# A change to a kernel

A Trainium2 kernel in raw Bass. Each change is traced through the code before it is run; then its result is given, and at the end why.

## The inputs

From the reference program:

~~~python
kernel_name = 'mk_early_fusion_d2_tok_img512_r4_8cd5a3'
~~~

The reference program's inputs, by name, type and shape:

~~~text
x: float32 [16, 112, 112, 3]
txt: float32 [16, 77, 128]
L0_tok_conv_w: float32 [16, 16, 15, 128]
L0_tok_conv_b: float32 [128]
L0_tok_gamma: float32 [128]
L0_tok_beta: float32 [128]
L0_tok_dense_w: float32 [128, 128]
L0_tok_dense_b: float32 [128]
L0_attn_in_proj_w: float32 [384, 128]
L0_attn_in_proj_b: float32 [384]
L0_attn_out_proj_w: float32 [128, 128]
L0_attn_out_proj_b: float32 [128]
L0_attn_t: float32 [8]
L0_ffn_Wr: float32 [128, 4]
L0_ffn_br: float32 [4]
L0_ffn_Wgate: float32 [4, 128, 4]
L0_ffn_bgate: float32 [4, 4]
L0_ffn_W1: float32 [16, 128, 512]
L0_ffn_W3: float32 [16, 128, 512]
L0_ffn_W2: float32 [16, 512, 128]
L1_attn_Wx0: float32 [128, 1280]
L1_attn_Wh0: float32 [256, 1280]
L1_attn_b0: float32 [1280]
L1_attn_Wx1: float32 [256, 1280]
L1_attn_Wh1: float32 [256, 1280]
L1_attn_b1: float32 [1280]
L1_attn_Wfc: float32 [256, 128]
L1_attn_bfc: float32 [128]
L1_ffn_W1: float32 [8, 128, 256]
L1_ffn_b1: float32 [8, 256]
L1_ffn_W2: float32 [8, 256, 128]
L1_ffn_b2: float32 [8, 128]
L1_ffn_Wg: float32 [128, 8]
L1_ffn_bg: float32 [8]
~~~

## The kernel

This version passes the check below. Parts that the changes do not touch are left out, as marked.

~~~python
import math
from contextlib import ExitStack
import concourse.bass as bass
from concourse import mybir
F32 = mybir.dt.float32
F32R = mybir.dt.float32r
BF16 = mybir.dt.bfloat16
F16 = mybir.dt.float16
I32 = mybir.dt.int32
ALU = mybir.AluOpType
ACT = mybir.ActivationFunctionType
AX = mybir.AxisListType.X
P = 128
BATCH, SIDE, COLORS = 16, 112, 3
# ... lines 15 to 21 left out
NBLK = 4
BLK = TOKENS // NBLK
TILES = TOKENS // SEQ
D = 128
# ... lines 26 to 50 left out
H_SCALE = 1024.0
W_SCALE = 64.0
ROUND = 4
LAG = 3
HID_SCALE = 4.0
# ... lines 56 to 68 left out
F_ROW = 2 * F0
X1_LOADS = (0, 1, 3, 7, 12, 17, NT1)
CONV_B, GAMMA, BETA, DENSE_B, OUT_B, FC_B, QKV_B = 0, 1, 2, 3, 4, 5, 6
# ... lines 72 to 81 left out
def build(nc, taps_in, patches_in, txt_in, cols_in, const_in, dense_in, qkvw_in, outw_in, heads_in, w0_in,
# ... lines 83 to 87 left out
    with ExitStack() as ctx:
        SBUF_AT, SBUF_END = 16512, 229344
        top = [SBUF_AT]
        def sb(name, shape, dt=F32, at=None):
            here = top[0] if at is None else at
            size = math.prod(shape[1:]) * (2 if dt == F16 else 4)
# ... lines 94 to 96 left out
            return nc.alloc_sbuf_tensor_at(name, shape, dt, offset=here)
        sems = {}
        def sg(name):
            if name not in sems:
                sems[name] = ctx.enter_context(nc.semaphore(name))
            return sems[name]
# ... lines 103 to 109 left out
        bank = [b[:, :] for b in low_banks] + [quad[:, i, :] for i in range(4)]
# ... lines 111 to 115 left out
        eps = sb("eps", [P, 3])
        half_mean = sb("half_mean", [P, 2, 32])
        spread_row = sb("spread_row", [P, 2, P])
        warm = sb("warm", [P, 1])
        one = sb("one", [P, 1])
# ... lines 121 to 139 left out
        sq = view(NBLK * BLK).rearrange("p (u n) -> p u n", u=NBLK)
# ... lines 141 to 273 left out
        def link(dve, ins):
            steps[0] += 1
            ins.then_inc(sg("dve_step"), 1)
            dve.wait_ge(sg("dve_step"), steps[0])
        def col(i):
            return cols[:, i:i + 1]
        def blk(t, j):
            return t[:, j * BLK:(j + 1) * BLK]
        def split3(eng, acc, aH, aL, bH, bL, start, stop):
            eng.matmul(acc, aH, bH, start=start, stop=False, skip_group_check=True)
            eng.matmul(acc, aH, bL, start=False, stop=False, skip_group_check=True)
            return eng.matmul(acc, aL, bH, start=False, stop=stop, skip_group_check=True)
        SPREAD_ROWS = 5 + 3 * NBLK
        AGAIN = {"tok": 0, "ln1": 0, "ln2": 0, "ln3": 0, "ln4": 1}
        STAGES = {"tok": 1, "ln1": 2, "ln2": 3, "ln3": 4, "ln4": 5}
        NORM = {"tok": 0, "ln1": 2, "ln2": 2 + NBLK, "ln3": 2 + 2 * NBLK, "ln4": 2 + 3 * NBLK}
        def normed(eng, tag, blocks=NBLK):
            eng.wait_ge(sg("normed"), NORM[tag] + AGAIN[tag] + blocks)
        def norm_pe(pe, tag, src, banks, wait, between=lambda: None):
            n = len(src)
            for j in range(n):
                wait(pe, j)
                pe.matmul(banks[j][:, 0:src[j].shape[1]], mean_mat[:, :], src[j], start=True, stop=True
                          ).then_inc(sg("mean"), 1)
            pe.wait_ge(sg("spread_row"), SPREAD_ROWS)
            for j in range(n):
                variance_of(pe, tag, j, src[j].shape[1] // 2, banks[n])
            between()
            pe.wait_ge(sg("inverted"), STAGES[tag] + AGAIN[tag])
            for j in range(n):
                scale_of(pe, j, src[j].shape[1] // 2, banks[j])
        def variance_of(pe, tag, j, width, out):
            pe.wait_ge(sg("squared"), NORM[tag] + j + 1)
            for h in range(2):
                ins = pe.matmul(out[32 * j:32 * j + 32, 0:width], half_mean[:, h, :],
                                sq[:, j, h * width:(h + 1) * width], start=h == 0, stop=h == 1)
            ins.then_inc(sg("variance"), 1)
        def scale_of(pe, j, width, out):
            part = slice(32 * j, 32 * j + 32)
            for h in range(2):
                ins = pe.matmul(out[:, h * width:(h + 1) * width], spread_row[part, h, :],
                                sq[part, 0, 0:width], start=True, stop=True)
            ins.then_inc(sg("scale_ps"), 1)
# ... lines 317 to 331 stand in the diff
                dve.wait_ge(sg("mean"), NORM[tag] + j + 1)
# ... lines 333 to 341 stand in the diff
                dve.tensor_tensor(dst[j], dst[j], banks[j][:, 0:src[j].shape[1]], ALU.mult).then_inc(sg("normed"), 1)
        xn_blocks = [blk(xn, j) for j in range(NBLK)]
        st_blocks = [blk(stream, j) for j in range(NBLK)]
        conv_blocks = [conv[:, j * EBLK:(j + 1) * EBLK] for j in range(2)]
        emb_blocks = [emb[:, j * EBLK:(j + 1) * EBLK] for j in range(2)]
        PARTS = (slice(0, RCH // 2), slice(RCH // 2, RCH))
        EARLY = 6
        W_FETCHES = [len(range(u, E0, EARLY)) for u in range(EARLY)]
        NUMBERS = 6 + PICKS
        def number(at, n, parts=P):
            return numbers[0:parts, at:at + n]
        def w_raw(e):
            if e >= 2 * EARLY:
                return late_raw[:, e - 2 * EARLY, :]
            at = E0 - EARLY + e % EARLY
            return w0s[:, at * 2 * W0:(at + 1) * 2 * W0].bitcast(F32)
        def w_half(e, s):
            return w0s[:, (2 * e + s) * W0:(2 * e + s + 1) * W0]
        LOW_POOL = (0, 1, 2, 6, 7, 8, 9)
        SCALED_LATER = EARLY + 2
        LATE = range(2 * EARLY, E0)
        LOW_DVE = (3, 4, 5, 10, 11, *LATE)
        def w_done(eng, e):
            if e in LOW_POOL:
                eng.wait_ge(sg("w_low"), LOW_POOL.index(e) + 1)
            else:
                eng.wait_ge(sg("w_low_dve"), LOW_DVE.index(e) + 1)
        def w_high(act, e, part=slice(0, W0), last=True):
            act.wait_ge(sg(f"fetched{e % EARLY}"), 16 * (e // EARLY + 1))
            if e >= E0 - EARLY:
                w_done(act, e - (E0 - 2 * EARLY))
            ins = act.activation(w_half(e, 0)[:, part], w_raw(e)[:, part], ACT.Copy, scale=W_SCALE)
            if last:
                ins.then_inc(sg("w_high"), 1)
            if e in LOW_POOL and e != SCALED_LATER:
                w_scaled(act, e)
        def w_scaled(act, e):
            act.activation(w_raw(e), w_raw(e), ACT.Copy, scale=W_SCALE).then_inc(sg("w_scaled"), 1)
        def w_low_pool(pool, e):
            pool.wait_ge(sg("w_scaled"), LOW_POOL.index(e) + 1)
            pool.tensor_tensor(w_half(e, 1), w_raw(e), w_half(e, 0), ALU.subtract).then_inc(sg("w_low"), 1)
        def w_low_dve(dve, e, part=slice(0, W0), last=True):
            dve.wait_ge(sg("w_high"), e + 1)
            ins = dve.scalar_tensor_tensor(out=w_half(e, 1)[:, part], in0=w_raw(e)[:, part], scalar=W_SCALE,
                                           in1=w_half(e, 0)[:, part], op0=ALU.mult, op1=ALU.subtract)
# ... lines 387 to 402 left out
        def tok_pool(pool):
            pool.memset(mean_mat[:, :], 1.0 / D).then_inc(sg("filled"), 1)
            pool.memset(eps[:, 0:1], 1e-3).then_inc(sg("filled"), 1)
            pool.memset(eps[:, 1:2], 1e-5).then_inc(sg("filled"), 1)
# ... lines 407 to 410 left out
            pool.memset(one[:, :], 1.0).then_inc(sg("filled"), 1)
            pool.memset(warm[:, :], 0.0).then_inc(sg("filled"), 1)
            pool.memset(eps[:, 2:3], 1e-5 / H_SCALE ** 2).then_inc(sg("filled"), 1)
# ... lines 414 to 452 left out
        def distance_bias(dve):
# ... lines 454 to 460 left out
            dve.reciprocal(slope[:, 3, :], slope[:, 2, :]).then_inc(sg("slope"), 1)
# ... lines 462 to 540 left out
        def att_pe(pe):
# ... lines 542 to 546 left out
            def step(m, u):
                project, weigh = here(m, 0, BATCH - 1), here(m, 3, BATCH + 2)
                w = (u - 3) % ROUND
                if here(m, 1, BATCH):
# ... lines 551 to 554 left out
                    for h in range(HEADS):
                        a, j = divmod(h, HALF)
                        rows = slice(PAD * j, PAD * (j + 1))
# ... lines 558 to 597 left out
        def att_act(act):
            norm_act(act, "ln1", [xn_blocks[j] for j in WORDS_FIRST], bank, 1)
            act.activation(warm[:, :], warm[:, :], ACT.Exp)
            for e in range(3, EARLY):
                w_high(act, e)
            def step(m, u):
# ... lines 604 to 615 left out
                if here(m, 0, BATCH - 1):
# ... lines 617 to 619 left out
                    for w in range(4):
                        ins = act.activation(qk[:, u % 2, w, :], bank[0][:, w * SEQ:(w + 1) * SEQ], ACT.Identity,
                                             bias=col(QKV_B + w))
                    ins.then_inc(sg("qk"), 1)
                if here(m, 3, BATCH + 2):
                    act.wait_ge(sg("heads_ps"), m - 2)
                    settle(act)
                    for a in range(2):
                        ins = act.activation(at_image(headsT[:, a], m - 3), bank[1][:, a * SEQ:(a + 1) * SEQ],
                                             ACT.Identity, bias=col(QKV_B + 4 + a))
# ... lines 630 to 633 left out
        def att_dve(dve):
            norm_dve(dve, "ln1", [st_blocks[j] for j in WORDS_FIRST], [xn_blocks[j] for j in WORDS_FIRST], bank)
            dve.wait_ge(sg("decay"), 1)
            def step(m, u):
# ... lines 638 to 653 left out
                if here(m, 2, BATCH + 1):
# ... lines 655 to 658 left out
                    dve.reciprocal(srec[:, v, :], ssum[:, v, :]).then_inc(sg("srec"), 1)
# ... lines 660 to 688 left out
        LN3_BANK, LN3_ROWS = [bank[4 + j] for j in range(NBLK)], bank[0]
        LN3 = NORM["ln3"]
        HALF_BLK = BLK // 2
        FIRST = slice(0, 4)
        FIRST_COLS, REST_COLS = slice(0, FIRST.stop * BATCH), slice(FIRST.stop * BATCH, BLK)
# ... lines 694 to 704 left out
        REC_PARTS = ((slice(0, IF), W_SCALE / 2), (slice(IF, GP), W_SCALE))
# ... lines 706 to 716 left out
        def third(r):
            return slice(r * W0 // LATE_EVERY, (r + 1) * W0 // LATE_EVERY)
# ... lines 719 to 731 left out
        def ffn_sp(sp):
# ... lines 733 to 750 left out
            for w in range(7):
                if w == 0:
                    sp.wait_ge(sg("inverted"), STAGES["ln2"])
# ... lines 754 to 790 left out
        def ffn_pe(pe):
# ... lines 792 to 894 left out
            def centre_pe(j, ready, part=slice(0, BLK)):
                pe.wait_ge(sg("routed"), ready)
                return pe.matmul(LN3_BANK[j][:, part], centre, st_blocks[j][:, part], start=True, stop=True)
            pe.wait_ge(sg("bias"), 1)
            for t in range(TILES):
                j = t // QUARTER
                if t == 3 * QUARTER:
                    variance_of(pe, "ln3", 0, HALF_BLK, LN3_ROWS)
                    variance_of(pe, "ln3", 1, HALF_BLK, LN3_ROWS)
# ... lines 904 to 909 left out
            centre_pe(NBLK - 1, NBLK, slice(0, HALF_BLK))
            centre_pe(NBLK - 1, NBLK + 1, slice(HALF_BLK, BLK)).then_inc(sg("mean"), 1)
            variance_of(pe, "ln3", NBLK - 2, HALF_BLK, LN3_ROWS)
            variance_of(pe, "ln3", NBLK - 1, HALF_BLK, LN3_ROWS)
            pe.wait_ge(sg("inverted"), STAGES["ln3"])
            pe.wait_ge(sg("centred"), LN3 + 1)
            pe.matmul(LN3_BANK[0][:, FIRST_COLS], spread_row[0:32, 0, :], sq[0:32, 0, FIRST_COLS], start=True, stop=True
                      ).then_inc(sg("scale_ps"), 1)
        def rest_of_scales(pe):
            pe.wait_ge(sg("inverted"), STAGES["ln3"] + 1)
            pe.wait_ge(sg("normed"), LN3 + 1)
            pe.matmul(LN3_BANK[0][:, FIRST.stop * BATCH:HALF_BLK], spread_row[0:32, 0, :],
                      sq[0:32, 0, FIRST.stop * BATCH:HALF_BLK], start=True, stop=True)
            pe.matmul(LN3_BANK[0][:, HALF_BLK:BLK], spread_row[0:32, 1, :], sq[0:32, 0, 0:HALF_BLK], start=True, stop=True
                      ).then_inc(sg("scale_ps"), 1)
            for j in range(1, NBLK):
                pe.wait_ge(sg("centred"), LN3 + j + 1)
                scale_of(pe, j, HALF_BLK, LN3_BANK[j])
        def ffn_act(act):
# ... lines 929 to 932 left out
            for j in range(NBLK):
                act.wait_ge(sg("rows_ps"), j + 1)
                act.activation(x16[:, j * QUARTER:(j + 1) * QUARTER, 0, :],
                               bank[ROWS_BANK[j]][0:SEQ, :].rearrange("p (t d) -> p t d", t=QUARTER), ACT.Copy,
                               scale=H_SCALE).then_inc(sg("x16_high"), 1)
# ... lines 938 to 940 left out
            act.activation(warm[:, :], warm[:, :], ACT.Silu)
            for t in range(TILES):
                if t % HOT_TILES == 0:
                    act.wait_ge(sg("one_hots"), tile_hot_at(t // HOT_TILES))
                hot = tile_hot[:, t * PICKS:(t + 1) * PICKS, :].rearrange("p k n -> p (k n)")
                act.activation(hot, hot, ACT.Copy, scale=number(N_TOK + t, 1, SEQ)).then_inc(sg("tile_hot"), 1)
            def turned(i):
                act.wait_ge(sg("xT_ps"), i + 1)
                if i >= 4:
                    act.wait_ge(sg("up_ps"), i - 3)
                act.activation(xT[:, i % 4, :], T_bank, ACT.Copy).then_inc(sg("xT"), 1)
            def high(i):
                act.wait_ge(sg("turned_ps0"), BATCH + i + 1)
                if i >= 2:
                    act.wait_ge(sg("y_ps"), i - 1)
                act.activation(hidT[:, i % 2, 0, :], hidT_bank[i % 2], ACT.Copy).then_inc(sg("hid_high"), 1)
            turned(0)
            for i in range(NT + 1):
                if 0 < i and i + PE_AHEAD < NT:
                    turned(i + PE_AHEAD)
                if i < NT:
                    act.wait_ge(sg("gate_ps"), i + 1)
                    if i >= 2:
                        act.wait_ge(sg("gated"), i - 1)
                    act.activation(silu[:, i % 2, :], gate_bank(i), ACT.Silu, scale=1.0 / (H_SCALE * W_SCALE)
                                   ).then_inc(sg("silu"), 1)
                if i == 0:
                    for ahead in range(1, PE_AHEAD + 1):
                        turned(ahead)
                if i >= 1:
                    high(i - 1)
                if late_tile(i) is not None:
                    e, r = late_tile(i)
                    w_high(act, e, third(r), r == LATE_EVERY - 1)
                if rec_tile(i) is not None:
                    w, r = rec_tile(i)
                    if r == 0:
                        if w == 0:
                            act.wait_ge(sg("w_low_dve"), len(LOW_DVE))
                        act.wait_ge(sg("rec_in"), 16 * (w + 1))
                    part, scale = REC_PARTS[r]
                    ins = act.activation(rec_w[:, w, 0, part], rec_raw[:, part], ACT.Copy, scale=scale)
                    if r == 1:
                        ins.then_inc(sg("rec_high"), 1)
            def centred(j):
                act.wait_ge(sg("mean"), LN3 + j + 1)
# ... lines 987 to 993 stand in the diff
                    act.wait_ge(sg(name), value)
                act.activation(mixed[:, t, :], y_all[:, t, 0, :], ACT.Copy, scale=share[:, t:t + 1]
                               ).then_inc(sg("mix0"), 1)
                if t > 2 * QUARTER and t % QUARTER == 1:
                    centred(t // QUARTER - 2)
# ... lines 999 to 1006 stand in the diff
            by_tile = rank.rearrange("p (t i) k -> p t i k", t=TILES)
            code4 = code.rearrange("p (t g e) -> p t g e", t=TILES, g=GROUPS)
            dve.memset(taken[:, EW:EW + E0], 0.0)
            dve.memset(tiles_of, 0.0)
            w_low_dve(dve, LOW_DVE[3])
            dve.wait_ge(sg("route_in"), 32)
            dve.wait_ge(sg("route_pe"), AFTER["logits"])
            link(dve, dve.tensor_tensor(logit0.rearrange("p (t i) k -> p t (i k)", t=TILES),
                                   bank[0][0:SEQ, 0:TILES * 20].rearrange("p (t i) -> p t i", t=TILES),
                                   route_b.rearrange("p (z i) -> p z i", z=1).broadcast_to([SEQ, TILES, 20]),
                                   ALU.add))
            near = beat[:, 0:3 * n_soft].rearrange("p (n k) -> p n k", k=3)
            far = beat[:, 3 * n_soft:5 * n_soft].rearrange("p (n k) -> p n k", k=2)
            ends_beat = beat[:, 5 * n_soft:6 * n_soft]
            dve.tensor_tensor(near, logit0[:, :, 1:4], logit0[:, :, 0:3], ALU.is_gt)
            dve.tensor_tensor(far, logit0[:, :, 2:4], logit0[:, :, 0:2], ALU.is_gt)
            link(dve, dve.tensor_tensor(ends_beat, logit0[:, :, 3], logit0[:, :, 0], ALU.is_gt))
            order = number(N_COUNT, 4, SEQ).rearrange("p (z k) -> p z k", z=1).broadcast_to([SEQ, n_soft, 4])
            dve.tensor_tensor(rank[:, :, 0:3], near, order[:, :, 0:3], ALU.add)
            link(dve, dve.tensor_scalar(rank[:, :, 3], near[:, :, 2], -1.0, 3.0, ALU.mult, ALU.add))
            link(dve, dve.tensor_tensor(rank[:, :, 1:3], rank[:, :, 1:3], near[:, :, 0:2], ALU.subtract))
            link(dve, dve.tensor_tensor(rank[:, :, 0:2], rank[:, :, 0:2], far, ALU.add))
            link(dve, dve.tensor_tensor(rank[:, :, 2:4], rank[:, :, 2:4], far, ALU.subtract))
            dve.tensor_tensor(rank[:, :, 0], rank[:, :, 0], ends_beat, ALU.add)
            link(dve, dve.tensor_tensor(rank[:, :, 3], rank[:, :, 3], ends_beat, ALU.subtract))
            def per_group(v):
                return v.rearrange("p t (g z) -> p t g z", z=1).broadcast_to([SEQ, TILES, GROUPS, 4])
            def groups(v):
                return v.rearrange("p (t i) k -> p t i k", t=TILES)
            def by_expert(v):
                return v.rearrange("p (t g e) -> p t g e", t=TILES, g=GROUPS)
            link(dve, dve.tensor_scalar(second, rank, 2.0, None, ALU.is_lt))
            dve.tensor_tensor(by_expert(taken[:, 0:EW]), per_group(groups(second)[:, :, 0, :]),
                              groups(second)[:, :, 1:, :], ALU.mult).then_inc(sg("route_dve"), 1)
            four = groups(pick)[:, :, 0, :]
            link(dve, dve.tensor_scalar(four, by_tile[:, :, 0, :], 4.0, None, ALU.mult))
            link(dve, dve.tensor_tensor(code4, per_group(four), by_tile[:, :, 1:, :], ALU.add))
            link(dve, dve.tensor_reduce(top_p[:, 0, :], logit0, AX, ALU.max))
            dve.tensor_tensor(prob, logit0, spread(top_p[:, 0, :]), ALU.subtract).then_inc(sg("route_dve"), 1)
            def rows_low(j):
                dve.wait_ge(sg("x16_high"), j + 1)
                dve.scalar_tensor_tensor(out=x16[:, j * QUARTER:(j + 1) * QUARTER, 1, :],
                                         in0=bank[ROWS_BANK[j]][0:SEQ, :].rearrange("p (t d) -> p t d", t=QUARTER),
                                         scalar=H_SCALE, in1=x16[:, j * QUARTER:(j + 1) * QUARTER, 0, :],
# ... lines 1051 to 1075 left out
            def one_hots(hot, a, t0, n, width):
                wanted = place16[:, a, :].rearrange("p (k t z) -> p t k z", k=PICKS, z=1)[:, t0:t0 + n]
                counted = count16[0:SEQ, 0:width].rearrange("p (a b n) -> p a b n", a=1, b=1)
                dve.tensor_tensor(hot[:, t0 * PICKS:(t0 + n) * PICKS, :].rearrange("p (t k) n -> p t k n", k=PICKS),
                                  counted.broadcast_to([SEQ, n, PICKS, width]),
                                  wanted.broadcast_to([SEQ, n, PICKS, width]), ALU.is_equal
# ... lines 1082 to 1114 left out
            link(dve, dve.reciprocal(top_p[:, 1, :], top_p[:, 0, :]))
# ... lines 1116 to 1119 left out
        def shares(dve, n):
# ... lines 1121 to 1137 left out
            elif n == 4:
                link(dve, dve.reciprocal(top_p[:, 1, :], top_p[:, 0, :]))
# ... lines 1140 to 1169 left out
        def ffn_dve(dve):
# ... lines 1171 to 1182 left out
            for i in range(NT + DOWN_LAG):
                if i < NT:
# ... lines 1185 to 1188 left out
                    dve.scalar_tensor_tensor(out=hid[:, i % 2, :], in0=up_bank(i),
                                             scalar=HID_SCALE / (H_SCALE * W_SCALE), in1=silu[:, i % 2, :],
# ... lines 1191 to 1198 left out
                if rec_tile(i - 3) is not None:
                    w, r = rec_tile(i - 3)
                    dve.wait_ge(sg("rec_high"), w + 1)
                    part, scale = REC_PARTS[r]
                    ins = dve.scalar_tensor_tensor(out=rec_w[:, w, 1, part], in0=rec_raw[:, part], scalar=scale,
                                                   in1=rec_w[:, w, 0, part], op0=ALU.mult, op1=ALU.subtract)
# ... lines 1205 to 1210 left out
            dve.tensor_tensor(centre, ident, mean_mat[:, :], ALU.subtract).then_inc(sg("bias"), 1)
# ... lines 1212 to 1228 left out
            add_rows(dve, st_blocks[NBLK - 1][:, 0:HALF_BLK], bank[MIX_BANK[NBLK - 1]][:, 0:HALF_BLK], NBLK)
            add_rows(dve, st_blocks[NBLK - 1][:, HALF_BLK:BLK], bank[1][:, 0:HALF_BLK], NBLK + 1)
# ... lines 1231 to 1234 left out
        def biases(dve):
# ... lines 1236 to 1242 left out
            for step in range(PAIR):
                for part, scale in ((slice(0, 2 * KH), H_SCALE * W_SCALE / 2), (slice(2 * KH, GCH), H_SCALE * W_SCALE)):
                    ins = dve.tensor_scalar(
                        bias_sel[0:96, :].rearrange("p (m s b) -> p m s b", m=GCH, s=PAIR)[:, part, step, :],
                        const[0:96, C_SEL:C_SEL + GW].rearrange("p (m b) -> p m b", m=GCH)[:, part],
                        scale, None, ALU.mult)
                ins.then_inc(sg("bias"), 1)
        BEHIND = 2 * PAIR
        FC_BANK = (2, 3, 0, 1)
        LN4_BANKS = [bank[i] for i in (*FC_BANK, 4)]
# ... lines 1253 to 1255 left out
        FC_PARTS = [(j, slice(0, BLK)) for j in range(NBLK - 1)]
        FC_OUT = [bank[b] for b in (*FC_BANK, 6)]
        FC_PARTS += [(NBLK - 1, slice(0, SPLIT * BATCH - (NBLK - 1) * BLK)),
                     (NBLK - 1, slice(SPLIT * BATCH - (NBLK - 1) * BLK, BLK))]
# ... lines 1260 to 1272 left out
        def rec_sp(sp):
# ... lines 1274 to 1280 left out
            for u in range(2):
                half = slice(u * E1 // 2, (u + 1) * E1 // 2)
                sp.dma_start(f_raw[:, half, :], f_in[half].rearrange("e p n -> p e n")).then_inc(sg("f_in"), 16)
        def rec_pool(pool):
            normed(pool, "ln3", 1)
            def load(t, q):
                if here(t, 2 * PAIR, SEQ):
                    pool.wait_ge(sg("pre_y0"), t - 3)
                if isinstance(t, int) and t in (FIRST.stop, FIRST.stop + PAIR):
                    normed(pool, "ln3", 2 if t == FIRST.stop else NBLK + 1)
# ... lines 1291 to 1316 left out
        def f_high(act, e):
            act.activation(fw[:, e * F_ROW:e * F_ROW + F0], f_raw[:, e, :], ACT.Copy, scale=W_SCALE
                           ).then_inc(sg("f_high"), 1)
        def connected(act, n):
            j, part = FC_PARTS[n]
# ... lines 1322 to 1324 left out
            act.activation(fc_sb[:, j % 2, part], FC_OUT[n][:, part], ACT.Identity, bias=col(FC_B),
                           scale=1.0 / H_SCALE).then_inc(sg("fc_sb"), 1)
        def add_connected(dve, n):
            j, part = FC_PARTS[n]
            dve.wait_ge(sg("fc_sb"), n + 1)
            dve.tensor_tensor(st_blocks[j][:, part], st_blocks[j][:, part], fc_sb[:, j % 2, part], ALU.add
                              ).then_inc(sg("recurred"), 1)
        def centre1_pe(pe, j):
            pe.wait_ge(sg("centre1"), 1)
            pe.wait_ge(sg("recurred"), j + 1 if j < NBLK - 1 else len(FC_PARTS))
            pe.matmul(LN4_BANKS[j][:, 0:BLK], centre1, st_blocks[j], start=True, stop=True).then_inc(sg("mean"), 1)
        def rec_pe(pe):
            pe.wait_ge(sg("bias"), PAIR + 1)
# ... lines 1338 to 1343 left out
            def high_weights(l, q, w, operand, first, which):
                for m in which:
                    mm = pe.matmul(chunk_at(l, q, m, first, operand.shape[1]), rec_w[:, w, 0, m * P:(m + 1) * P], operand,
                                   start=False, stop=False, skip_group_check=True)
                return mm
            def low_weights(l, q, w, operand, first, which):
                for m in which:
                    mm = pe.matmul(chunk_at(l, q, m, first, operand.shape[1])[:, :, 0, :],
# ... lines 1352 to 1367 left out
            def own(l, n, u, states):
# ... lines 1369 to 1373 left out
                for part in (SOONER, LATER):
                    for k in range(KH):
                        mm = high_weights(l, q, w + k, states[k], odd, part)
# ... lines 1377 to 1385 left out
            def connect(n, k):
                j, part = FC_PARTS[n]
                if k == 0:
                    pe.wait_ge(sg("fcw_in"), 16)
                    pe.wait_ge(sg("hist"), (j * BLK + part.stop + BATCH - 1) // BATCH)
                    pe.wait_ge(sg("sum_x0"), 2 * (SEQ - 2 if j < 2 else SEQ))
                    pe.wait_ge(sg("sum_y0"), SEQ - 2 if j < 2 else SEQ)
                mm = pe.matmul(FC_OUT[n][:, part], fc_w[:, k, :],
                               blk(hist_k[:, k].rearrange("p t b -> p (t b)"), j)[:, part],
# ... lines 1395 to 1404 left out
            def both(t, u):
# ... lines 1406 to 1423 left out
                if here(t, PAIR, SEQ + 1):
                    if odd == 0:
                        if isinstance(t, int) and t in (PAIR, 2 * PAIR):
                            normed(pe, "ln3", t + 1)
# ... lines 1428 to 1435 left out
                            if isinstance(t, int) and t == PAIR + 1:
                                mm.then_inc(sg(name), 1)
                if here(t, BEHIND + 1, SEQ + BEHIND - 1):
                    own_rest(1, t - BEHIND, u, states1)
                for j, k in FC_AFTER.get(t, ()) if isinstance(t, int) else ():
                    connect(j, k)
            wave(pe, both)
            centre1_pe(pe, 0)
            for k in range(KH):
                connect(NBLK, k)
        UNSCALE = 1.0 / (H_SCALE * W_SCALE)
        def rec_act(act):
            act.activation(warm[:, :], warm[:, :], ACT.Sigmoid)
            def gates_x(l, n):
                act.wait_ge(sg(f"sum_x{l}"), n * 2)
                act.activation(gates[:, l, 0:3 * SW], pre[:, l, 0:3 * SW], ACT.Tanh, scale=UNSCALE
                               ).then_inc(sg(f"gates{l}"), 1)
            def gate_out(l, n):
                act.wait_ge(sg(f"sum_y{l}"), n)
                act.activation(gates[:, l, OUT:OUT + SW], pre[:, l, 3 * SW:4 * SW], ACT.Sigmoid, scale=UNSCALE
                               ).then_inc(sg(f"tanh_c{l}"), 1)
            def memory(l, n):
                act.activation(gates[:, l, MEM:MEM + SW], pre[:, l, 4 * SW:5 * SW], ACT.Tanh, scale=UNSCALE
                               ).then_inc(sg(f"tanh_c{l}"), 1)
            def cell_of(l, n):
                act.wait_ge(sg(f"cell{l}"), n)
                act.activation(tanh_c[:, l], gates[:, l, CELL:CELL + SW], ACT.Tanh, scale=0.5)
            def both(t, u):
                for l, n, there in ((0, t + 1, here(t, 0, SEQ - 1)),
                                    (1, t - BEHIND + 1, here(t, BEHIND, SEQ + BEHIND - 1))):
                    if there:
                        gates_x(l, n)
                        cell_of(l, n)
                        gate_out(l, n)
                        memory(l, n)
                if isinstance(t, int) and t == SEQ:
                    act.wait_ge(sg("fg_in"), 48)
                    act.activation(b2[:, :, 0, :], b2_row, ACT.Copy, scale=HID_SCALE * W_SCALE
                                   ).then_inc(sg("f_high"), 1)
                if isinstance(t, int) and t == SEQ + 1:
                    act.wait_ge(sg("f_in"), 32)
                    f_high(act, 0)
                if isinstance(t, int) and t in (SEQ + 2, SEQ + 3):
# ... lines 1479 to 1485 stand in the diff
            def apply(n):
                j, cols_of = (0, FIRST_COLS) if n == 0 else (0, REST_COLS) if n == 1 else (n - 1, slice(0, BLK))
                dve.wait_ge(sg("centred"), LN3 + j + 1)
                dve.wait_ge(sg("scale_ps"), LN3 + n + 1)
                dve.tensor_tensor(xn_blocks[j][:, cols_of], xn_blocks[j][:, cols_of], LN3_BANK[j][:, cols_of], ALU.mult
                                  ).then_inc(sg("normed"), 1)
# ... lines 1492 to 1502 stand in the diff
                if name == "y":
                    dve.wait_ge(sg(f"pre_y{l}"), n)
                else:
                    dve.wait_ge(sg(f"pre_x{l}"), n * 2 - 1 if name == "a" else n * 2)
                dve.tensor_reduce(pre[:, l, first * BATCH:(first + count) * BATCH].rearrange("p (m b) -> p m b", b=BATCH),
                                  src[:, 0:count * 64].rearrange(
                                      "p (m s g b) -> p s m b g", m=count, s=PAIR, g=2)[:, u % PAIR], AX, ALU.add
                                  ).then_inc(sg(f"sum_y{l}" if name == "y" else f"sum_x{l}"), 1)
            def products(l, n):
                dve.wait_ge(sg(f"gates{l}"), n)
                dve.scalar_tensor_tensor(out=prod[:, l], in0=gates[:, l, 0:2 * SW], scalar=1.0,
                                         in1=gates[:, l, CAND:CAND + 2 * SW], op0=ALU.add, op1=ALU.mult
                                         ).then_inc(sg(f"part{l}"), 1)
            def new_cell(l, n):
                dve.wait_ge(sg(f"part{l}"), n * 3 - 2)
                dve.scalar_tensor_tensor(out=gates[:, l, CELL:CELL + SW], in0=prod[:, l, SW:2 * SW], scalar=0.5,
                                         in1=prod[:, l, 0:SW], op0=ALU.mult, op1=ALU.add
                                         ).then_inc(sg(f"cell{l}"), 1)
            def pair_of(l, u):
                return hpair1[:, u % 2] if l else hpair0[:, u // PAIR, :, u % PAIR]
            def new_state(l, n, u):
                if l == 1 and isinstance(n, int) and n > SEQ - 6:
                    dve.wait_ge(sg("hist"), n - 4)
                dve.wait_ge(sg(f"tanh_c{l}"), 2 * n - 1)
                dve.scalar_tensor_tensor(out=out_h[:, l], in0=gates[:, l, OUT:OUT + SW], scalar=H_SCALE,
                                         in1=tanh_c[:, l], op0=ALU.mult, op1=ALU.mult).then_inc(sg(f"part{l}"), 1)
            def store_state(l, n, u):
                dve.wait_ge(sg(f"part{l}"), n * 3 - 1)
                dve.wait_ge(sg(f"tanh_c{l}"), 2 * n)
                high = pair_of(l, u)[:, :, 0, :]
                full = hfull[:, l, u, :].rearrange("p (k b) -> p k b", k=KH)
                mem = gates[:, l, MEM:MEM + SW].rearrange("p (k b) -> p k b", k=KH)
                scaled = out_h[:, l].rearrange("p (k b) -> p k b", k=KH)
                dve.scalar_tensor_tensor(out=high, in0=mem, scalar=H_SCALE, in1=scaled, op0=ALU.mult, op1=ALU.add
                                         ).then_inc(sg(f"high{l}"), 1)
                dve.scalar_tensor_tensor(out=full, in0=mem, scalar=H_SCALE, in1=scaled, op0=ALU.mult, op1=ALU.add
                                         ).then_inc(sg(f"part{l}"), 1)
            def store_low(l, n, u):
                dve.wait_ge(sg(f"part{l}"), n * 3)
                dve.tensor_tensor(pair_of(l, u)[:, :, 1, :], hfull[:, l, u, :].rearrange("p (k b) -> p k b", k=KH),
                                  pair_of(l, u)[:, :, 0, :], ALU.subtract).then_inc(sg(f"state{l}"), 1)
            def both(t, u):
# ... lines 1545 to 1612 left out
        def last_pool(pool):
            pool.wait_ge(sg("centred"), NORM["ln4"] + NBLK)
# ... lines 1615 to 1623 left out
            for t in range(TILES):
# ... lines 1625 to 1628 left out
                if t == TILES // 2 - 1:
                    pool.memset(warm[:, :], 0.0).then_inc(sg("numbers"), 1)
# ... lines 1631 to 1635 left out
        def last_pe(pe):
            for j in range(1, NBLK):
                centre1_pe(pe, j)
            for j in range(NBLK):
                variance_of(pe, "ln4", j, HALF_BLK, LN4_BANKS[NBLK])
            keep_clock(pe, bank[6], 8)
            pe.wait_ge(sg("inverted"), STAGES["ln4"] + AGAIN["ln4"])
            for j in range(NBLK):
                pe.wait_ge(sg("centred"), NORM["ln4"] + j + 1)
                scale_of(pe, j, HALF_BLK, LN4_BANKS[j])
            pe.wait_ge(sg("fg_in"), 48)
            for t in range(TILES):
                normed(pe, "ln4", t * NBLK // TILES + 1)
# ... lines 1649 to 1697 left out
            def down(i, r):
# ... lines 1699 to 1708 left out
                bias = b2.rearrange("p e s d -> p (e s d)")[0:1, bass.ds(r, F_ROW)].rearrange("p (s d) -> p s d", s=F_ROW // D)
                pe.matmul(y_bank, ones[0:1, :], bias[:, 0:2], start=False, stop=True,
                          skip_group_check=True).then_inc(sg("y_ps"), 1)
            pe.wait_ge(sg("route_dve"), AFTER["expert1"])
            at_of = [expert_of(i) for i in range(NT1)]
            pe.wait_ge(sg("numbers"), NUMBERS + 5)
            keep_clock(pe, bank[7], KEPT)
            pe.wait_ge(sg("f_low"), E1 + 1)
            pe.wait_ge(sg("numbers"), NUMBERS + 4)
            pe.wait_ge(sg("x16_high"), NBLK + NBLK)
            pe.wait_ge(sg("x16_low"), NBLK + NBLK)
            for i in range(NT1 + DOWN_LAG1):
                for k in range(TURN_AHEAD1) if i == 0 else ():
                    turn(k)
                if i + TURN_AHEAD1 < NT1:
                    turn(i + TURN_AHEAD1)
                if i < NT1:
                    up(i, at_of[i])
                if i >= DOWN_LAG1:
                    down(i - DOWN_LAG1, at_of[i - DOWN_LAG1])
            for t in range(TILES):
                j = t // QUARTER
                if t % QUARTER == 0:
                    pe.wait_ge(sg(f"y1_in{j}"), 16)
                mm = pe.transpose(bank[OUT1_BANK[j]][:, t % QUARTER * SEQ:(t % QUARTER + 1) * SEQ], y1[:, t, :],
                                  ident[0:SEQ, 0:SEQ])
                if t % QUARTER == QUARTER - 1:
                    mm.then_inc(sg("out_ps"), 1)
        def f_low(dve, e):
            dve.wait_ge(sg("f_high"), e + 2)
            high = fw[:, e * F_ROW:e * F_ROW + F0]
            dve.scalar_tensor_tensor(out=fw[:, e * F_ROW + F0:(e + 1) * F_ROW], in0=f_raw[:, e, :], scalar=W_SCALE,
                                     in1=high, op0=ALU.mult, op1=ALU.subtract).then_inc(sg("f_low"), 1)
        def b2_low(dve):
            dve.wait_ge(sg("f_high"), 1)
            dve.scalar_tensor_tensor(out=b2[:, :, 1, :], in0=b2_row, scalar=HID_SCALE * W_SCALE, in1=b2[:, :, 0, :],
                                     op0=ALU.mult, op1=ALU.subtract).then_inc(sg("f_low"), 1)
            dve.tensor_scalar(f_bias, cols[:, FB1:FB1 + E1 * C1], HID_SCALE, None, ALU.mult).then_inc(sg("f_bias"), 1)
        def last_act(act):
            def squared(j):
                act.wait_ge(sg("mean"), NORM["ln4"] + j + 1)
                act.activation(sq[:, j, 0:BLK], LN4_BANKS[j][:, 0:BLK], ACT.Square).then_inc(sg("squared"), 1)
            def centred(j):
                act.activation(xn_blocks[j], LN4_BANKS[j][:, 0:BLK], ACT.Copy).then_inc(sg("centred"), 1)
            for j in range(NBLK):
# ... lines 1754 to 1761 stand in the diff
                f_high(act, e)
            act.activation(warm[:, :], warm[:, :], ACT.Relu)
            for j in range(NBLK):
                act.wait_ge(sg("rows_ps"), NBLK + j + 1)
                act.activation(xrow16[:, j * QUARTER:(j + 1) * QUARTER, 0:D],
                               bank[ROWS1_BANK[j]][0:SEQ, :].rearrange("p (t d) -> p t d", t=QUARTER), ACT.Copy,
                               scale=H_SCALE).then_inc(sg("x16_high"), 1)
            def turned(i):
                act.wait_ge(sg("xT_ps"), NT + i + 1)
                if i >= 4:
                    act.wait_ge(sg("f_up"), i - 3)
                act.activation(x1T[:, i % 4, :], T1_banks[i % 2], ACT.Copy).then_inc(sg("xT"), 1)
            def bias_of(i):
                return nc.values_load(expert1_at[0:1, 1, i:i + 1], engines=(mybir.EngineType.Activation,), min_val=0,
                                      max_val=(E1 - 1) * C1,
                                      skip_runtime_bounds_check_because="expert1_f is the minimum with the last expert")
            act.wait_ge(sg("route_dve"), AFTER["expert1"])
            act.wait_ge(sg("f_bias"), 1)
            for i in range(TURN_AHEAD1):
                turned(i)
            for i in range(NT1):
                if i + TURN_AHEAD1 < NT1:
                    turned(i + TURN_AHEAD1)
                r = bias_of(i)
                act.wait_ge(sg("f_up"), i + 1)
                if i >= 2:
                    act.wait_ge(sg("f_hid_low"), i - 1)
                for c in range(C1):
                    ins = act.activation(hid1[:, i % 2, c * P:(c + 1) * P], up1_banks[i % 2][:, c * P:(c + 1) * P], ACT.Relu,
                                         bias=f_bias[:, bass.ds(r + c, 1)], scale=HID_SCALE / (H_SCALE * W_SCALE))
                ins.then_inc(sg("f_relu"), 1)
                act.wait_ge(sg("f_relu"), i + 1)
                if i >= 3:
                    act.wait_ge(sg("y_ps"), NT + i - 2)
                act.activation(hid1T[:, i % 3, 0, :], hid1[:, i % 2, :], ACT.Copy).then_inc(sg("f_hid_high"), 1)
        def last_dve(dve):
            def first_halves():
                b2_low(dve)
                dve.memset(tiles1, 0.0)
# ... lines 1801 to 1808 stand in the diff
            def spread(v):
                return v.rearrange("p (t z) -> p t z", z=1).broadcast_to([SEQ, TILES, E1])
            def tiles(a):
                return tiles1[:, a, 8:8 + E1]
            def rows_low(j):
                dve.wait_ge(sg("x16_high"), NBLK + j + 1)
                dve.scalar_tensor_tensor(out=xrow16[:, j * QUARTER:(j + 1) * QUARTER, D:2 * D],
                                         in0=bank[ROWS1_BANK[j]][0:SEQ, :].rearrange("p (t d) -> p t d", t=QUARTER),
                                         scalar=H_SCALE, in1=xrow16[:, j * QUARTER:(j + 1) * QUARTER, 0:D],
                                         op0=ALU.mult, op1=ALU.subtract).then_inc(sg("x16_low"), 1)
            for e in range(LOW_FIRST, LOW_AHEAD):
                f_low(dve, e)
            taken_tiles = taken1[:, 0:EW1].rearrange("p (t e) -> p t e", t=TILES)
            dve.wait_ge(sg("f_logits"), 1)
            dve.wait_ge(sg("fg_in"), 48)
            link(dve, dve.tensor_tensor(logit, bank[7][0:SEQ, 0:TILES * E1].rearrange("p (t e) -> p t e", t=TILES),
                                   fg_b.rearrange("p (z e) -> p z e", z=1).broadcast_to([SEQ, TILES, E1]), ALU.add))
            link(dve, dve.tensor_reduce(best[:, 0], logit, AX, ALU.max))
            link(dve, dve.tensor_tensor(chosen, logit, spread(best[:, 0]), ALU.is_equal))
            link(dve, dve.tensor_tensor(chosen, chosen,
                                   const[0:SEQ, C_PRI:C_PRI + E1].rearrange("p (z e) -> p z e", z=1).broadcast_to(
                                       [SEQ, TILES, E1]), ALU.mult))
            link(dve, dve.tensor_reduce(best[:, 1], chosen, AX, ALU.max))
            dve.tensor_tensor(taken_tiles, chosen, spread(best[:, 1]), ALU.is_equal).then_inc(sg("route_dve"), 1)
            rows_low(0)
            rows_low(1)
            dve.wait_ge(sg("route_pe"), AFTER["prefix1"])
            link(dve, dve.tensor_scalar(tiles(5), PREFIX1[0:SEQ, EW1:EW1 + E1], 1.0 / P, 0.5 - 0.5 / P, ALU.mult, ALU.add))
            link(dve, dve.tensor_scalar(tiles(0), tiles(5), WHOLE, WHOLE, ALU.add, ALU.subtract))
            for a in range(3):
                link(dve, dve.tensor_tensor(tiles(a + 1), tiles(a), tiles1[:, a, 8 - (1 << a):8 - (1 << a) + E1], ALU.add))
            link(dve, dve.tensor_tensor(tiles(5), tiles(3), tiles(0), ALU.subtract))
            link(dve, dve.scalar_tensor_tensor(out=place1, in0=tiles(5).rearrange("p (z e) -> p z e", z=1).broadcast_to(
                                                   [SEQ, TILES, E1]), scalar=float(P),
                                               in1=PREFIX1[0:SEQ, 0:EW1].rearrange("p (t e) -> p t e", t=TILES),
                                               op0=ALU.mult, op1=ALU.add))
            link(dve, dve.tensor_tensor(place1, place1, taken_tiles, ALU.mult))
            link(dve, dve.tensor_reduce(slot_f, place1, AX, ALU.add))
            dve.tensor_copy(slot, slot_f).then_inc(sg("route_dve"), 1)
            link(dve, dve.tensor_scalar(tiles(4), tiles(3), number(N_PART, 1, SEQ), None, ALU.is_lt))
            link(dve, dve.tensor_reduce(expert1_f[:, 0:1], tiles(4), AX, ALU.add))
            dve.tensor_scalar(expert1_f[:, 1:2], expert1_f[:, 0:1], float(E1 - 1), float(F_ROW), ALU.min, ALU.mult)
            dve.tensor_scalar(expert1_f[:, 2:3], expert1_f[:, 0:1], float(E1 - 1), float(C1), ALU.min, ALU.mult
# ... lines 1852 to 1915 left out
def kernel(**inputs):
# ... lines 1917 to 1920 left out
    def padded_heads(v):
        v = v.reshape(v.shape[:-1] + (HEADS, HD))
        z = np.zeros(v.shape[:-1] + (PAD,), v.dtype)
        z[..., :HD] = v
        return z.reshape(v.shape[:-2] + (2, P))
# ... lines 1926 to 1973 left out
    args = [nc.dram_tensor(k, v.shape, mybir.dt.from_np(v.dtype), kind="ExternalInput").ap()
# ... lines 1975 to 1980 left out
~~~

## The check

Each version is built for the chip and then run in the instruction-level simulator with its race detector on. The run must end, and the outputs must be finite and agree with the reference within bounds. A version can fail by a data race, a semaphore race, a deadlock, NaN or inf, wrong values, a read of memory that it has not written, or a refusal by the build. The simulator fills memory that was never written with NaN and refuses most reads of bytes that still belong to an earlier tile. The race detector takes semaphore waits and drains, with what follows from them, as order. Queue order serves between TensorE's matmuls and transposes, except in the row-tile case below; on another engine it does not order a compute instruction's write after an earlier compute instruction's read, whatever the distance. It also counts as data races, when nothing orders them, two engines on one PSUM bank and 32-partition quadrant, reads included; two matmuls from different row tiles of one tiling mode into one bank and quadrant; and two Pool instructions in which different Q7 cores both read or both write the same 16 partitions, the cores being counted from each operand's start partition. A wait on an engine's compute instruction covers its earlier compute instructions. Most reads of SBUF or PSUM bytes last written under another tensor's name are refused, padding included.

## Change 1, to the kernel above

~~~diff
--- before.py
+++ after.py
@@ -317,15 +317,15 @@
         def norm_act(act, tag, dst, banks, e, between=lambda: None):
             n = len(dst)
             act.wait_ge(sg("filled"), 5)
-            act.activation(warm[:, :], warm[:, :], ACT.Sqrt)
+            act.activation(warm[:, :], one[:, :], ACT.Abs_reciprocal_sqrt)
             for j in range(n):
                 act.wait_ge(sg("centred"), NORM[tag] + j + 1)
                 act.activation(sq[:, j, 0:dst[j].shape[1]], dst[j], ACT.Square).then_inc(sg("squared"), 1)
             between()
             act.wait_ge(sg("variance"), NORM[tag] + n)
             width = dst[0].shape[1] // 2
-            act.activation(sq[0:32 * n, 0, 0:width], banks[n][0:32 * n, 0:width], ACT.Sqrt,
-                           bias=eps[0:32 * n, e:e + 1]).then_inc(sg("deviation"), 1)
+            act.activation(sq[0:32 * n, 0, 0:width], banks[n][0:32 * n, 0:width], ACT.Abs_reciprocal_sqrt,
+                           bias=eps[0:32 * n, e:e + 1]).then_inc(sg("inverted"), 1)
         def norm_dve(dve, tag, src, dst, banks, between=lambda: None, ahead=lambda: None):
             n = len(dst)
             for j in range(n):
@@ -333,9 +333,6 @@
                 dve.tensor_tensor(dst[j], src[j], banks[j][:, 0:src[j].shape[1]], ALU.subtract
                                   ).then_inc(sg("centred"), 1)
             ahead()
-            dve.wait_ge(sg("deviation"), STAGES[tag])
-            width = dst[0].shape[1] // 2
-            dve.reciprocal(sq[0:32 * n, 0, 0:width], sq[0:32 * n, 0, 0:width]).then_inc(sg("inverted"), 1)
             between()
             for j in range(n):
                 dve.wait_ge(sg("scale_ps"), NORM[tag] + AGAIN[tag] + j + 1)
@@ -987,7 +984,7 @@
                 act.activation(sq[:, j, 0:BLK], LN3_BANK[j][:, 0:BLK], ACT.Square).then_inc(sg("squared"), 1)
                 act.activation(xn_blocks[j], LN3_BANK[j][:, 0:BLK], ACT.Copy).then_inc(sg("centred"), 1)
             act.wait_ge(sg("filled"), 6)
-            act.activation(warm[:, :], warm[:, :], ACT.Sqrt)
+            act.activation(warm[:, :], one[:, :], ACT.Abs_reciprocal_sqrt)
             for t in range(TILES):
                 if t % 2 == 0:
                     name, value = y_loaded(t // 2)
@@ -999,8 +996,8 @@
             centred(NBLK - 2)
             centred(NBLK - 1)
             act.wait_ge(sg("variance"), LN3 + NBLK)
-            act.activation(sq[:, 0, 0:HALF_BLK], LN3_ROWS[:, 0:HALF_BLK], ACT.Sqrt, bias=eps[:, 2:3],
-                           scale=1.0 / H_SCALE ** 2).then_inc(sg("deviation"), 1)
+            act.activation(sq[:, 0, 0:HALF_BLK], LN3_ROWS[:, 0:HALF_BLK], ACT.Abs_reciprocal_sqrt, bias=eps[:, 2:3],
+                           scale=1.0 / H_SCALE ** 2).then_inc(sg("inverted"), 2)
         def route(dve):
             def spread(v, n=n_soft, k=4):
                 return v.rearrange("p (n z) -> p n z", z=1).broadcast_to([SEQ, n, k])
@@ -1479,7 +1476,7 @@
                     connected(act, t - SEQ - 2)
             wave(act, both)
             connected(act, 2)
-            act.activation(warm[:, :], warm[:, :], ACT.Sqrt)
+            act.activation(warm[:, :], one[:, :], ACT.Abs_reciprocal_sqrt)
             connected(act, 3)
             connected(act, 4)
         def rec_dve(dve):
@@ -1492,11 +1489,7 @@
             for l in range(2):
                 dve.memset(gates[:, l, CELL:CELL + SW], 0.0).then_inc(sg("cell_zero"), 1)
             dve.wait_ge(sg("cell_zero"), 2)
-            dve.wait_ge(sg("deviation"), STAGES["ln3"])
-            dve.reciprocal(sq[:, 0, FIRST_COLS], sq[:, 0, FIRST_COLS]).then_inc(sg("inverted"), 1)
             apply(0)
-            rest = slice(FIRST.stop * BATCH, HALF_BLK)
-            dve.reciprocal(sq[:, 0, rest], sq[:, 0, rest]).then_inc(sg("inverted"), 1)
             def sum_part(l, n, u, name):
                 x, y = pair_banks(l, u // PAIR)
                 src, first, count = {"x": (x, 0, BCH), "a": (y, BCH, XCH - BCH), "y": (y[:, (XCH - BCH) * 64:], XCH, GCH - XCH)}[name]
@@ -1754,8 +1747,8 @@
                 squared(j)
             centred(0)
             act.wait_ge(sg("variance"), NORM["ln4"] + NBLK)
-            act.activation(sq[:, 0, 0:HALF_BLK], LN4_BANKS[NBLK][:, 0:HALF_BLK], ACT.Sqrt, bias=eps[:, 1:2]
-                           ).then_inc(sg("deviation"), 1)
+            act.activation(sq[:, 0, 0:HALF_BLK], LN4_BANKS[NBLK][:, 0:HALF_BLK], ACT.Abs_reciprocal_sqrt, bias=eps[:, 1:2]
+                           ).then_inc(sg("inverted"), 1)
             for j in range(1, NBLK):
                 centred(j)
             for e in range(LOW_FIRST, E1):
@@ -1801,8 +1794,6 @@
                 link(dve, dve.memset(taken1[:, EW1:EW1 + E1], 0.0))
             first_halves()
             f_low(dve, 0)
-            dve.wait_ge(sg("deviation"), STAGES["ln4"])
-            dve.reciprocal(sq[:, 0, 0:HALF_BLK], sq[:, 0, 0:HALF_BLK]).then_inc(sg("inverted"), 1)
             for j in range(NBLK):
                 dve.wait_ge(sg("scale_ps"), NORM["ln4"] + AGAIN["ln4"] + j + 1)
                 dve.tensor_tensor(xn_blocks[j], xn_blocks[j], LN4_BANKS[j][:, 0:BLK], ALU.mult).then_inc(sg("normed"), 1)
~~~

### Trace

1. Hunks in order.
 - `norm_act`: the warm-up reads `one` instead of `warm`. The `[32n, width]` activation becomes `Abs_reciprocal_sqrt` and increments `inverted` by 1 instead of `deviation`.
 - `norm_dve`: drops a `deviation` wait and a reciprocal of `sq` that incremented `inverted`.
 - `ffn_act`: warm-up as above; the ln3 activation into `sq[:, 0, 0:HALF_BLK]` increments `inverted` by 2.
 - `rec_act`: warm-up as above.
 - `rec_dve`: drops a `deviation` wait and two reciprocals (first columns, rest).
 - `last_act`: the ln4 activation increments `inverted` by 1.
 - `last_dve`: drops the `deviation` wait and the reciprocal.

2. Count of `inverted`. Before, tok, ln1 and ln2 took it to 1, 2, 3; ln3 to 4 and then 5; ln4 to 6. Now the three `norm_act` calls give 1, 2, 3, ln3 goes from 3 to 5, and ln4 gives 6. The waits are `STAGES[tag] + AGAIN[tag]` = 1, 2, 3 in `norm_pe`, `STAGES["ln2"]` = 3 in `ffn_sp`, 4 in `ffn_pe`, 5 in `rest_of_scales`, and 5 + 1 = 6 in `last_pe`. Each is reachable. All increments now come from ScalarE, so no two engines compete to meet one wait. No printed line still waits on `deviation`; one in a left-out line could not be seen.

3. Is an increment of 2 on a compute instruction legal? The Trainium skill's overview lists compute semaphores as incremented by 1, against 16 for DMA. That line sets out a convention; it describes no builder refusal of `.then_inc(sg("inverted"), 2)`, and no printed line rejects it. Some risk of H remains here.

4. Is `one` written before the first read? Pool order is `mean_mat`, `eps[0]`, `eps[1]`, then left-out lines, then `one`, `warm`, `eps[2]`. Printed increments of `filled` number these 1, 2, 3, 4, 5, 6, which agrees with the wait of 5 before `warm` and 6 before `eps[:, 2:3]`. `act.wait_ge(sg("filled"), 5)` therefore covers `one` at 4. It is `[P, 1]` like `warm`, and holds 1.0, so the result is finite. No later printed write to `one` exists.

5. Writes of `warm` on ScalarE. Can a later `warm -> warm` activation (Exp, Silu, Sigmoid, Relu) meet the new write unordered? Between the ln1 warm-up and Exp stands the wait on `variance`, which follows PE's wait on `squared`, incremented by ScalarE after the warm-up. In ln3 the chain is `variance` through `squared` again, before Sigmoid. In `rec_act` the write precedes the ln4 `squared`, whose `variance` wait precedes Relu. The new warm-ups read less of `warm` than the old ones did. The Pool memset of `warm` in `last_pool` follows `centred` for ln4, itself after the `rec_act` warm-up; its relation to Relu rests on left-out lines, and ScalarE's program order there is unchanged.

6. `sq` in the ordinary norm, n = 4. ScalarE squares blocks 0..3 after `centred` NORM+1..NORM+4; PE `variance_of` reads `sq[:, j, ...]` and increments `variance`. ScalarE waits `variance` NORM+4, so all PE reads of `sq` have ended before it overwrites slot 0. PE then waits `inverted`, and `scale_of` reads the finished values. No DVE access to `sq` is left to be ordered.

7. The banks: `scale_of` overwrites `banks[j]`, which DVE read in its subtract. Formerly `inverted` came from DVE after those subtracts. Now ScalarE has itself waited for every `centred` before incrementing, so the subtracts are still covered. ScalarE's read of `banks[n]` is complete when it increments. DVE's multiply still waits on `scale_ps`, which follows.

8. ln3 in detail. `ffn_pe` waits `inverted` >= 4 (met at 5) and `centred` LN3+1, and writes `LN3_BANK[0][:, FIRST_COLS]`; ScalarE's two reads of that bank precede its increment. DVE `apply(0)` waits `scale_ps` LN3+1, multiplies, and increments `normed`. `rest_of_scales` finds `inverted` 5 already met. Would PE then write bank 4 while DVE reads it? No: `pe.wait_ge(sg("normed"), LN3 + 1)` stands before the matmul. For j = 1..3 the `centred` waits and `apply`'s `scale_ps` waits are untouched. The early jump to 5 is harmless, as all of `sq[:, 0, 0:HALF_BLK]` was written by that one instruction.

9. Does PE lose an ordering on the end of `ffn_dve`, since DVE no longer supplies `inverted` 4? PE's `centre_pe(NBLK - 1, NBLK + 1, ...)` waits `routed`, which covers the two printed `add_rows` reads of PSUM, bank 1 included. `rec_pe` has its own wait on `bias`, and the remaining scales wait on DVE's `normed`. Lines 1231 to 1234 are left out, so any later DVE work there cannot be tested.

10. ln4. ScalarE now raises `inverted` to 6 before `centred(1)` to `centred(3)` run. Can PE overwrite `LN4_BANKS[1]` under ScalarE's Copy? `pe.wait_ge(sg("centred"), NORM["ln4"] + j + 1)` before each `scale_of` prevents it. DVE waits `scale_ps` per block, so both `xn_blocks` and the bank are ready. `first_halves` and `f_low(0)` keep their own `f_high` waits; ScalarE's path to those does not wait on DVE's removed reciprocal. No cycle appears.

11. `ffn_sp` waits `inverted` >= 3 at `w == 0` of its `for w in range(7)` loop, before a DMA. Formerly that covered any DVE work passed as `ahead()` in ln2; now it covers ScalarE's work and, through it, the DVE subtracts, but not such work. Whether ln2 passes any `ahead()` work and where the DMA lands are in left-out lines. Likewise DVE's `between()` no longer follows `deviation`. This is the one lost ordering, and no printed line shows an overlap.

12. Values. ACTIVATE computes func(scale * in + bias), so the new result is (var + eps)^-1/2. In ln3, scale 1/H² with bias 1e-5/H² gives H over the deviation, as sqrt and then reciprocal did. The operand is var plus a positive eps, so the absolute value changes nothing and there is no pole. The ScalarE page warns about `Rsqrt` and `Reciprocal` accuracy; the Trainium skill does not say how accurate `Abs_reciprocal_sqrt` is. A small relative error would scale a normalized column and could matter for near-tied routing.

13. Operand legality: PSUM read and fp32 SBUF write on ScalarE, with a `[P, 1]` bias from `eps`, are the same operands as before. Only the function name is new.

14. Weighing. Counts agree, `sq` and bank ownership are closed by `variance`, `inverted`, `centred` and `normed`, and the arithmetic is equivalent. The riskiest new access is PE's overwrite of `LN3_BANK[0]` after the early jump to 5, closed by `pe.wait_ge(sg("normed"), LN3 + 1)`. Residual risks are the unseen DMA after ln2 (a race), acceptance of the function or of the increment of 2, and table accuracy. The forecast is a pass.

Verdict before the run: it passes the check (chance of passing: 70 in 100).

### Result

The version passed the check.

## Why change 1 passed

A near version failed with a data race:

~~~text
PsumBankConflict: PSUM bank conflict (core 0): PE WRITE(bank0) and the earlier Activation READ(bank0) both use PSUM bank 0, partitions 0-31, and nothing orders them: the earlier instruction is Activation instruction #489 and engine PE is only synchronized with Activation instructions through #488.
Prior Instruction I-12786 : ACT Activation out=[dt.float32@area_63_set+64:[[22752, 128], [1, 188]]] in=[dt.float32@bank0_set+64:[[512, 128], [1, 188]], dt.float32@eps_54_set+2:[[3, 128], [1, 1]], 0.00000095367431640625, 0] func=ActivationFunctionType.Abs_reciprocal_sqrt  update:S[inverted]++1
[cut]
~~~

From that version to this one:

~~~diff
--- before.py
+++ after.py
@@ -997,7 +997,6 @@
             centred(NBLK - 1)
             act.wait_ge(sg("variance"), LN3 + NBLK)
-            for part in (FIRST_COLS, slice(FIRST.stop * BATCH, HALF_BLK)):
-                act.activation(sq[:, 0, part], LN3_ROWS[:, part], ACT.Abs_reciprocal_sqrt, bias=eps[:, 2:3],
-                               scale=1.0 / H_SCALE ** 2).then_inc(sg("inverted"), 1)
+            act.activation(sq[:, 0, 0:HALF_BLK], LN3_ROWS[:, 0:HALF_BLK], ACT.Abs_reciprocal_sqrt, bias=eps[:, 2:3],
+                           scale=1.0 / H_SCALE ** 2).then_inc(sg("inverted"), 2)
         def route(dve):
             def spread(v, n=n_soft, k=4):
~~~

The delicate place is `LN3_ROWS`, which is `bank[0]`, read by ScalarE for the ln3 rows. `ffn_pe` waits `inverted` at `STAGES["ln3"]` = 4, and `rest_of_scales` waits for 5.

The near version split the activation into two, each adding 1. The first took `inverted` from 3 to 4 and released PE while the second was still reading bank 0. The message names that second one: input 188 columns starting at +64, `update:S[inverted]++1`, with PE synchronized only through #488 while the reader is #489. The message does not show the PE writer; likely it is a matmul on left-out lines that runs before PE waits for 5.

Here one activation reads all of `LN3_ROWS[:, 0:HALF_BLK]` and ends with `.then_inc(sg("inverted"), 2)`. The count goes from 3 to 5 at its completion, so a wait for 4 already covers the whole read.

Before the change, DVE waited `deviation` at `STAGES["ln3"]`, incremented by one whole-width activation, before its first reciprocal raised `inverted` to 4.

The deciding rule is in the message: nothing may leave PE and ScalarE unordered on one bank and quadrant. The PSUM page makes the same collision a hardware error on trn2. The chip was not run.

The trace in hindsight. Step 8 came nearest: one instruction makes the jump to 5 harmless. It argued this from `sq` and from bank 4, `LN3_BANK[0]`, and did not follow ScalarE's read of bank 0, where the near version broke. Step 14 accordingly ranks the wrong access as riskiest.

Step 11 is false in "This is the one lost ordering": `inverted` 4 also followed the `cell_zero` memsets in `rec_dve`, and 6 followed `first_halves()` and `f_low(dve, 0)`.

The pass settles, for the check, step 3's increment of 2, step 11's DMA and step 12's accuracy. Steps 9 and 11 leaned on left-out lines, and step 9 took it unseen that `add_rows` increments `routed`.

To carry over. When a semaphore increment moves from a later engine to the instruction that reads PSUM, check that the first value a waiter accepts comes only after every part of that bank's read, especially if the read is split in pieces.
